# A change to a kernel

A Trainium2 kernel in Tile for eight cores. Each change is traced through the code before it is run; then its result is given, and at the end why.

## The reference

~~~python
import numpy as np
import jax
import jax.numpy as jnp
def _softmax(x, axis=-1):
    return jax.nn.softmax(x, axis=axis)
def _gelu(x):
    return jax.nn.gelu(x, approximate=True)
def _silu(x):
    return jax.nn.silu(x)
def _sigmoid(x):
    return jax.nn.sigmoid(x)
def _layernorm(x, axis=-1, eps=1e-05):
    m = jnp.mean(x, axis=axis, keepdims=True)
    v = jnp.var(x, axis=axis, keepdims=True)
    return (x - m) / jnp.sqrt(v + eps)
def _scatter_add(tgt, idx, src, axis=0):
    return tgt.at[idx].add(src)
def _segment_sum(src, seg, n):
    return jax.ops.segment_sum(src, seg, n)
kernel_name = 'mk_sandwich_d1_jaxref_r8_29403e'
def setup_float32(seed: int=0):
    np.random.seed(seed)
    _w = jnp.asarray
    def _L0_attn_setup():
        import jax, jax.numpy as jnp
        import numpy as np
        import math
        B, L, D, H = (32, 64, 512, 32)
        HD = D // H
        key = jax.random.key(0)
        ks = jax.random.split(key, 9)
        s = 1.0 / math.sqrt(D)
        return {'x': jax.random.normal(ks[0], (B, L, D), jnp.float32), 'Wq': jax.random.normal(ks[1], (D, D), jnp.float32) * s, 'bq': jax.random.normal(ks[2], (D,), jnp.float32) * s, 'Wk': jax.random.normal(ks[3], (D, D), jnp.float32) * s, 'bk': jax.random.normal(ks[4], (D,), jnp.float32) * s, 'Wv': jax.random.normal(ks[5], (D, D), jnp.float32) * s, 'bv': jax.random.normal(ks[6], (D,), jnp.float32) * s, 'Wo': jax.random.normal(ks[7], (D, D), jnp.float32) * s, 'bo': jax.random.normal(ks[8], (D,), jnp.float32) * s}
    _L0_attn_in = _L0_attn_setup()
    def _L0_ffn_setup():
        import jax, jax.numpy as jnp
        import numpy as np
        THRESH_FACTOR = 0.7
        def _bitlinear(x, w, scale):
            w_abs = jnp.abs(w)
            thr = jnp.mean(w_abs) * THRESH_FACTOR
            wq = jnp.sign(w) * (w_abs > thr).astype(w.dtype)
            w_scaled = wq * scale
            return jnp.einsum('bsd,od->bso', x, w_scaled)
        key = jax.random.key(0)
        k1, k2, k3, k4 = jax.random.split(key, 4)
        dim, hidden = (512, 2048)
        x = jax.random.normal(k1, (2, 256, dim), dtype=jnp.float32)
        gate_w = jax.random.normal(k2, (hidden, dim), dtype=jnp.float32) / np.sqrt(dim)
        up_w = jax.random.normal(k3, (hidden, dim), dtype=jnp.float32) / np.sqrt(dim)
        down_w = jax.random.normal(k4, (dim, hidden), dtype=jnp.float32) / np.sqrt(hidden)
        return {'x': x, 'gate_w': gate_w, 'gate_scale': jnp.ones((hidden, 1), jnp.float32), 'up_w': up_w, 'up_scale': jnp.ones((hidden, 1), jnp.float32), 'down_w': down_w, 'down_scale': jnp.ones((dim, 1), jnp.float32)}
    _L0_ffn_in = _L0_ffn_setup()
    _d = {'L0_attn_x': _L0_attn_in['x'], 'L0_attn_Wq': _L0_attn_in['Wq'], 'L0_attn_bq': _L0_attn_in['bq'], 'L0_attn_Wk': _L0_attn_in['Wk'], 'L0_attn_bk': _L0_attn_in['bk'], 'L0_attn_Wv': _L0_attn_in['Wv'], 'L0_attn_bv': _L0_attn_in['bv'], 'L0_attn_Wo': _L0_attn_in['Wo'], 'L0_attn_bo': _L0_attn_in['bo'], 'L0_ffn_gate_w': _L0_ffn_in['gate_w'], 'L0_ffn_gate_scale': _L0_ffn_in['gate_scale'], 'L0_ffn_up_w': _L0_ffn_in['up_w'], 'L0_ffn_up_scale': _L0_ffn_in['up_scale'], 'L0_ffn_down_w': _L0_ffn_in['down_w'], 'L0_ffn_down_scale': _L0_ffn_in['down_scale']}
    _x0 = _d['L0_attn_x']
    _d['L0_attn_x'] = jax.random.normal(jax.random.fold_in(jax.random.key(0), 1), (2, 512, 512), dtype=_x0.dtype)
    del _x0
    return _d
def reference_float32(L0_attn_x, L0_attn_Wq, L0_attn_bq, L0_attn_Wk, L0_attn_bk, L0_attn_Wv, L0_attn_bv, L0_attn_Wo, L0_attn_bo, L0_ffn_gate_w, L0_ffn_gate_scale, L0_ffn_up_w, L0_ffn_up_scale, L0_ffn_down_w, L0_ffn_down_scale):
    def _L0_attn_ref(x, Wq, bq, Wk, bk, Wv, bv, Wo, bo):
        import jax, jax.numpy as jnp
        import numpy as np
        import math
        B, L, D, H = (32, 64, 512, 32)
        HD = D // H
        b, l, d = x.shape
        h, hd = (H, HD)
        q = (x @ Wq.T + bq).reshape(b, l, h, hd).transpose(0, 2, 1, 3)
        k = (x @ Wk.T + bk).reshape(b, l, h, hd).transpose(0, 2, 1, 3)
        v = (x @ Wv.T + bv).reshape(b, l, h, hd).transpose(0, 2, 1, 3)
        scores = jnp.einsum('bhqd,bhkd->bhqk', q, k) / math.sqrt(hd)
        causal = jnp.tril(jnp.ones((l, l), bool))
        scores = jnp.where(causal, scores, -jnp.inf)
        att = jax.nn.softmax(scores, axis=-1)
        out = jnp.einsum('bhqk,bhkd->bhqd', att, v)
        out = out.transpose(0, 2, 1, 3).reshape(b, l, d)
        return out @ Wo.T + bo
    def _L0_ffn_ref(x, gate_w, gate_scale, up_w, up_scale, down_w, down_scale):
        import jax, jax.numpy as jnp
        import numpy as np
        THRESH_FACTOR = 0.7
        def _bitlinear(x, w, scale):
            w_abs = jnp.abs(w)
            thr = jnp.mean(w_abs) * THRESH_FACTOR
            wq = jnp.sign(w) * (w_abs > thr).astype(w.dtype)
            w_scaled = wq * scale
            return jnp.einsum('bsd,od->bso', x, w_scaled)
        gate = _bitlinear(x, gate_w, gate_scale)
        up = _bitlinear(x, up_w, up_scale)
        hidden = jax.nn.silu(gate) * up
        out = _bitlinear(hidden, down_w, down_scale)
        return out
    x = L0_attn_x
    x = x + _layernorm(_L0_attn_ref(_layernorm(x, axis=-1), L0_attn_Wq, L0_attn_bq, L0_attn_Wk, L0_attn_bk, L0_attn_Wv, L0_attn_bv, L0_attn_Wo, L0_attn_bo), axis=-1)
    x = x + _layernorm(_L0_ffn_ref(_layernorm(x, axis=-1), L0_ffn_gate_w, L0_ffn_gate_scale, L0_ffn_up_w, L0_ffn_up_scale, L0_ffn_down_w, L0_ffn_down_scale), axis=-1)
    return x
_drawn_inputs = setup_float32
def setup_float32(seed=0):
    import zlib
    import numpy as np
    out = dict(_drawn_inputs(seed))
    spreads = {'L0_ffn_gate_scale': (1.0, 0.2),
     'L0_ffn_up_scale': (1.0, 0.2),
     'L0_ffn_down_scale': (1.0, 0.2)}
    factors = {}
    for name, (base, spread) in spreads.items():
        noise = np.random.default_rng([zlib.crc32(name.encode()), seed]).standard_normal(out[name].shape)
        drawn = base * np.exp(spread * noise) if base else spread * noise
        out[name] = jnp.asarray(drawn.astype(out[name].dtype))
    for name, factor in factors.items():
        out[name] = (out[name] * factor).astype(out[name].dtype)
    return out
def setup_inputs():
    return {k: jnp.asarray(v).astype(jnp.bfloat16) for k, v in setup_float32(0).items()}
def reference(**inputs):
    out = reference_float32(**{k: v.astype(jnp.float32) for k, v in inputs.items()})
    return jax.tree.map(lambda v: v.astype(jnp.bfloat16), out)
~~~

## The kernel

This version passes the check below.

~~~python
import concourse.bass as bass
from concourse import mybir
BF = mybir.dt.bfloat16
F32 = mybir.dt.float32
I32 = mybir.dt.int32
ET = mybir.EngineType
ALU = mybir.AluOpType
ACTF = mybir.ActivationFunctionType
AX = mybir.AxisListType
RG = [list(range(8))]
ALL = ("core_a", "core_b", "hbm")
HG = ("core_b", "hbm")
BIG = -1.0e30
SAFE = 75.0
def input_shard_spec():
    return {
        "L0_attn_x": (None, ALL, None),
        "L0_attn_Wq": (HG, None), "L0_attn_bq": (HG,),
        "L0_attn_Wk": (HG, None), "L0_attn_bk": (HG,),
        "L0_attn_Wv": (HG, None), "L0_attn_bv": (HG,),
        "L0_attn_Wo": (ALL, None),
        "L0_ffn_gate_w": (ALL, None), "L0_ffn_gate_scale": (ALL, None),
        "L0_ffn_up_w": (ALL, None), "L0_ffn_up_scale": (ALL, None),
        "L0_ffn_down_w": (None, ALL),
    }
def kernel(tc, ins, outs):
    nc = tc.nc
    out = outs[0]
    V, A, T, G, S = nc.vector, nc.scalar, nc.tensor, nc.gpsimd, nc.sync
    with (
        tc.sbuf_pool(name="const", bufs=1) as cp,
        tc.sbuf_pool(name="sb", bufs=1) as sb,
        tc.sbuf_pool(name="work", bufs=2) as wk,
        tc.psum_pool(name="ps_s", bufs=2) as ps_s,
        tc.psum_pool(name="ps_o", bufs=1) as ps_o,
        tc.psum_pool(name="ps_m", bufs=2) as ps_m,
    ):
        man = tc.manual_schedule(engines={ET.Pool, ET.SP, ET.PE, ET.Activation, ET.DVE})
        man.__enter__()
        x = sb.tile([128, 512], BF, name="x")
        S.dma_start(out=x[:], in_=ins["L0_attn_x"].rearrange("b t d -> (b t) d"))
        A.preload_act_table_set("natural_log_exp_and_others")
        wqkv = sb.tile([128, 3, 512], BF, name="wqkv")
        for i, n in enumerate(("Wk", "Wq", "Wv")):
            S.dma_start(out=wqkv[:, i, :], in_=ins["L0_attn_" + n][:, :])
        gw = sb.tile([128, 2, 512], BF, name="gw")
        S.dma_start(out=gw[:], in_=ins["L0_ffn_gate_w"].rearrange("(t p) d -> p t d", p=128))
        uw = sb.tile([128, 2, 512], BF, name="uw")
        S.dma_start(out=uw[:], in_=ins["L0_ffn_up_w"].rearrange("(t p) d -> p t d", p=128))
        dw = sb.tile([128, 4, 256], BF, name="dw")
        S.dma_start(out=dw[:], in_=ins["L0_ffn_down_w"].rearrange("(t p) d -> p t d", p=128))
        vecs = cp.tile([128, 1], BF, name="vecs")
        with nc.allow_non_contiguous_dma("small vector"):
            S.dma_start(out=vecs[:, 0:1], in_=ins["L0_attn_bq"].rearrange("(p o) -> p o", o=1))
        bvr = cp.tile([1, 128], BF, name="bvr")
        S.dma_start(out=bvr[:], in_=ins["L0_attn_bv"].rearrange("(o d) -> o d", o=1))
        wo = sb.tile([64, 512], BF, name="wo")
        S.dma_start(out=wo[:], in_=ins["L0_attn_Wo"][:, :])
        scg = cp.tile([128, 2, 256], BF, name="scg")
        for i, n in enumerate(("gate", "up")):
            S.dma_start(out=scg[:, i, :],
                        in_=ins["L0_ffn_%s_scale" % n].rearrange("h o -> (o h)").partition_broadcast(128))
        scd = cp.tile([128, 512], BF, name="scd")
        S.dma_start(out=scd[:], in_=ins["L0_ffn_down_scale"].rearrange("h o -> (o h)").partition_broadcast(128))
        bor = cp.tile([1, 512], BF, name="bor")
        S.dma_start(out=bor[:], in_=ins["L0_attn_bo"].rearrange("(o d) -> o d", o=1))
        xh = []
        for h in range(2):
            t = sb.tile([64, 512], BF, name="xh%d" % h)
            for b in range(2):
                S.dma_start(out=t[32 * b:32 * b + 32, :], in_=ins["L0_attn_x"][b, 32 * h:32 * h + 32, :])
            xh.append(t)
        idn = cp.tile([128, 128], BF, name="idn")
        G.memset(idn[:], 1.0)
        G.affine_select(out=idn[:], in_=idn[:], compare_op=ALU.is_equal, fill=0.0, base=0,
                        pattern=[[-1, 128]], channel_multiplier=1)
        maskq = cp.tile([128, 128], BF, name="maskq")
        G.memset(maskq[:], 0.0)
        G.affine_select(out=maskq[:], in_=maskq[:], compare_op=ALU.is_ge, fill=BIG, base=0,
                        pattern=[[-1, 128]], channel_multiplier=1)
        maskk = cp.tile([128, 128], BF, name="maskk")
        G.memset(maskk[:], 0.0)
        G.affine_select(out=maskk[:], in_=maskk[:], compare_op=ALU.is_ge, fill=BIG, base=0,
                        pattern=[[1, 128]], channel_multiplier=-1)
        epst = cp.tile([128, 1], F32, name="epst")
        V.memset(epst[:], 1e-5)
        nhalf = cp.tile([128, 1], F32, name="nhalf")
        V.memset(nhalf[:], -0.5)
        onesf = cp.tile([128, 128], F32, name="onesf")
        V.memset(onesf[:], 1.0 / (2048 * 512))
        ones = cp.tile([128, 128], BF, name="ones")
        V.memset(ones[:], 1.0)
        sl = sb.tile([128, 2, 2, 256], BF, name="sl")
        V.memset(sl[:], 0.0)
        dpat = cp.tile([128, 2, 32], BF, name="dpat")
        V.memset(dpat[:], 0.0)
        for a in range(2):
            V.memset(dpat[:, a, 16 * a:16 * a + 16], 1.0)
        vz = sb.tile([128, 4, 4, 2, 32], BF, name="vz")
        V.memset(vz[:], 0.0)
        xg = sb.tile([128, 4, 8, 64], BF, name="xg")
        ms_all = sb.tile([128, 8, 3], F32, name="ms_all")
        og = [sb.tile([128, 8, 32], BF, name="og%d" % h) for h in range(2)]
        wgu = [[sb.tile([128, 8, 4, 128], BF, name="wgu%d%d" % (t, g)) for g in range(2)] for t in range(2)]
        wdn = [sb.tile([128, 8, 512], BF, name="wdn%d" % t) for t in range(2)]
        wot = sb.tile([128, 8, 4, 64], BF, name="wot")
        fin = [sb.tile([64, 8, 512], BF, name="fin%d" % h) for h in range(2)]
        cc_ctx = tc.collective(replica_groups=RG, sems=13,
                               shared_outs=[xg[:], ms_all[:], wot[:]] + [o[:] for o in og] + [f[:] for f in fin]
                               + [w[:] for r in wgu for w in r] + [w[:] for w in wdn])
        cc = cc_ctx.__enter__()
        sem = list(cc.sems)
        def gather(dst, src):
            n = dst
            nd = len(src.shape) - 1
            ax = " ".join("abc"[:nd])
            s = sem.pop()
            if nd > 1:
                dst = dst.rearrange("p r %s -> p r (%s)" % (ax, ax))
                src = src.rearrange("p %s -> p (%s)" % (ax, ax))
            cc.remote_dma_broadcast_einops(dst, src, remote_sem=s, repeat="R p f -> S p R f")
            cc.wait_inc(s, 16, acquire=[n])
        dm = cp.tile([128, 2, 8, 64], BF, name="dm")
        G.memset(dm[:], 1.0)
        for h in range(2):
            G.affine_select(out=dm[:, h].rearrange("p g (r t) -> p g r t", r=2),
                            in_=dm[:, h].rearrange("p g (r t) -> p g r t", r=2), compare_op=ALU.is_ge, fill=0.0,
                            base=32 * h, pattern=[[0, 8], [64, 2], [1, 32]], channel_multiplier=-1)
        def stats(src, nm):
            st = wk.tile([src.shape[0], 6], F32, name=nm + "st")
            V.bn_stats(out=st[:], in_=src)
            mv = wk.tile([src.shape[0], 2], F32, name=nm + "mv")
            V.bn_aggr(out=mv[:], in_=st[:])
            return mv
        mv = stats(x[:], "l1")
        pm = cp.tile([128, 2], F32, name="pm")
        V.reduce_sum(out=pm[:], in_=idn[:].rearrange("p (j a d) -> p a j d", j=4, a=2), axis=AX.XY)
        pmq = cp.tile([128, 2], F32, name="pmq")
        V.tensor_scalar(out=pmq[:], in0=pm[:], scalar1=0.25, scalar2=None, op0=ALU.mult)
        hself = cp.tile([128, 8], F32, name="hself")
        V.reduce_sum(out=hself[:], in_=idn[:].rearrange("p (h d) -> p h d", h=8), axis=AX.X)
        hsel = cp.tile([128, 8], BF, name="hsel")
        V.tensor_copy(out=hsel[:], in_=hself[:])
        lnv = wk.tile([128, 1], F32, name="lnv")
        A.activation(out=lnv[:], in_=mv[:, 1:2], func=ACTF.Ln, bias=epst[:])
        rs1 = wk.tile([128, 1], F32, name="rs1")
        A.activation(out=rs1[:], in_=lnv[:], func=ACTF.Exp, scale=-0.5)
        xn = sb.tile([128, 512], BF, name="xn")
        V.tensor_scalar(out=xn[:], in0=x[:], scalar1=mv[:, 0:1], scalar2=rs1[:], op0=ALU.subtract, op1=ALU.mult)
        wT = sb.tile([128, 3, 4, 128], BF, name="wT")
        def w_transpose(i, cpy):
            tq = ps_m.tile([128, 4, 128], BF, name="tq", tag="m")
            for k in range(4):
                T.transpose(tq[:, k, :], wqkv[:, i, 128 * k:128 * k + 128], idn[:])
            cpy(out=wT[:, i, :, :], in_=tq[:])
        def warm(n):
            wm = ps_m.tile([128, 512], F32, name="wm", tag="m")
            for _ in range(n):
                T.matmul(wm[:], lhsT=idn[:], rhs=wT[:, 0].rearrange("p k c -> p (k c)"), start=True, stop=True)
        w_transpose(0, A.copy)
        xnt = sb.tile([128, 8, 4, 64], BF, name="xnt")
        tps = [ps_s.tile([128, 3 if i == 0 else 1, 128], BF, name="tp%d" % i, tag="s") for i in range(2)]
        for k in range(4):
            T.transpose(tps[k // 3][:, k % 3, :], xn[:, 128 * k:128 * k + 128], idn[:])
        for b in range(2):
            for i, (cpy, k0, k1) in enumerate(((V.tensor_copy, 0, 3), (A.copy, 3, 4))):
                cpy(out=xnt[:, 4 * b:4 * b + 4, k0:k1, :],
                    in_=tps[i][:, :, 64 * b:64 * b + 64].unsqueeze(1).broadcast_to([128, 4, k1 - k0, 64]))
        s = sem.pop()
        cc.remote_dma_broadcast_einops(xg[:], xnt[:], remote_sem=s, rearrange="R p S k t -> S p k R t")
        cc.wait_inc(s, 16, acquire=[xg[:]])
        w_transpose(1, A.copy)
        w_transpose(2, V.tensor_copy)
        msum = sb.tile([128, 3], F32, name="msum")
        for i, w in enumerate((gw, uw)):
            junk = wk.tile([128, 1024], BF, name="junk")
            A.activation(out=junk[:], in_=w[:].rearrange("p a b -> p (a b)"), func=ACTF.Abs,
                         accum_out=msum[:, i:i + 1])
        raw = [sb.tile([128, 2, 4, 128], BF, name="raw%d" % t) for t in range(3)]
        def raw_gu(t, cpy, pool=ps_s, tag="s"):
            tr = pool.tile([128, 2, 4, 128], BF, name="tr", tag=tag)
            for g, w in enumerate((gw, uw)):
                for k in range(4):
                    T.transpose(tr[:, g, k, :], w[:, t, 128 * k:128 * k + 128], idn[:])
            cpy(out=raw[t][:], in_=tr[:])
        V.tensor_reduce(out=msum[:, 2:3], in_=dw[:].rearrange("p a b -> p (a b)"), axis=AX.X, op=ALU.add,
                        apply_absolute_value=True)
        gather(ms_all[:], msum[:])
        raw_gu(0, V.tensor_copy)
        wot_s = sb.tile([128, 4, 64], BF, name="wot_s")
        tw = ps_m.tile([128, 4, 64], BF, name="tw", tag="m")
        for k in range(4):
            T.transpose(tw[:, k, :], wo[:, 128 * k:128 * k + 128], idn[0:64, 0:64])
        V.tensor_copy(out=wot_s[:], in_=tw[:])
        gather(wot[:], wot_s[:])
        bqf = cp.tile([128, 1], F32, name="bqf")
        V.tensor_copy(out=bqf[:], in_=vecs[:])
        warm(6)
        qz = sb.tile([128, 2, 512], BF, name="qz")
        qT = sb.tile([128, 512], BF, name="qT")
        kT = sb.tile([128, 512], BF, name="kT")
        sq = sb.tile([128, 2, 512], BF, name="sq")
        pk = [ps_m.tile([128, 256], F32, name="pk%d" % i, tag="m") for i in range(2)]
        pq = [ps_o.tile([128, 256], F32, name="pq%d" % i, tag="po%d" % i) for i in range(2)]
        for i in range(2):
            for k in range(4):
                T.matmul(pk[i][:], lhsT=wT[:, 0, k, :], rhs=xg[:, k, 4 * i:4 * i + 4, :].rearrange("p r t -> p (r t)"),
                         start=(k == 0), stop=(k == 3))
        A.copy(out=kT[:, 0:256], in_=pk[0][:])
        V.tensor_copy(out=kT[:, 256:512], in_=pk[1][:])
        V.tensor_tensor(out=sq[:, 1, :], in0=kT[:], in1=kT[:], op=ALU.mult)
        for i in range(2):
            for k in range(4):
                T.matmul(pq[i][:], lhsT=wT[:, 1, k, :],
                         rhs=xg[:, k, :, 32 * i:32 * i + 32], start=(k == 0), stop=(k == 3))
        A.activation(out=qT[:, 0:256], in_=pq[0][:], func=ACTF.Identity, bias=bqf[:])
        V.tensor_scalar(out=qT[:, 256:512], in0=pq[1][:], scalar1=bqf[:], scalar2=None, op0=ALU.add)
        V.tensor_tensor(out=sq[:, 0, :], in0=qT[:], in1=qT[:], op=ALU.mult)
        for a in range(2):
            V.tensor_scalar(out=qz[:, a, :], in0=qT[:], scalar1=pmq[:, a:a + 1], scalar2=None, op0=ALU.mult)
        pn = ps_m.tile([128, 2, 4, 8], F32, name="pn", tag="m")
        for i in (1, 0):
            for t in range(4):
                T.matmul(pn[:, i, t, :], lhsT=sq[:, i, 128 * t:128 * t + 128], rhs=hsel[:], start=True, stop=True)
        nmx = sb.tile([128, 2], BF, name="nmx")
        V.tensor_reduce(out=nmx[:], in_=pn[:].rearrange("p i t h -> p i (t h)"), axis=AX.X, op=ALU.max)
        pb = ps_m.tile([1, 2, 128], BF, name="pb", tag="m")
        for i in range(2):
            T.transpose(pb[:, i, :], nmx[:, i:i + 1], idn[:])
        pms = ps_s.tile([128, 24], F32, name="pms", tag="s")
        T.matmul(pms[:], lhsT=onesf[:], rhs=ms_all[:].rearrange("p r c -> p (r c)"), start=True, stop=True)
        bmx = sb.tile([1, 2], F32, name="bmx")
        V.tensor_reduce(out=bmx[:], in_=pb[:], axis=AX.X, op=ALU.max)
        flag = sb.tile([1, 1], I32, name="flag")
        V.tensor_scalar(out=flag[:], in0=bmx[:, 0:1], scalar1=bmx[:, 1:2], scalar2=0.98 * 16.0 * SAFE * SAFE,
                        op0=ALU.mult, op1=ALU.is_gt)
        mean = sb.tile([128, 3], F32, name="mean")
        V.reduce_sum(out=mean[:], in_=pms[:].rearrange("p (r c) -> p c r", r=8), axis=AX.X)
        thr = sb.tile([128, 2, 3], F32, name="thr")
        for s_ in range(2):
            V.tensor_scalar(out=thr[:, s_, :], in0=mean[:], scalar1=(0.7 if s_ == 0 else -0.7), scalar2=None,
                            op0=ALU.mult)
        fv = nc.values_load(flag[0:1, 0:1], engines=[ET.PE, ET.Activation, ET.DVE], min_val=0, max_val=1,
                            skip_runtime_bounds_check_because="flag is 0 or 1 by construction")
        with tc.If(fv > 0):
            slow_attention(nc, cp, sb, wk, ps_s, ps_o, ps_m, idn, ones, qz, kT, vz, dpat, sl, maskq, maskk)
        def ternary(src, i, sc, dst):
            gt = wk.tile([128, 512], BF, name="gt")
            V.tensor_scalar(out=gt[:], in0=src, scalar1=thr[:, 0, i:i + 1], scalar2=None, op0=ALU.is_gt)
            lt = wk.tile([128, 512], BF, name="lt")
            V.tensor_scalar(out=lt[:], in0=src, scalar1=thr[:, 1, i:i + 1], scalar2=None, op0=ALU.is_lt)
            V.tensor_tensor(out=gt[:], in0=gt[:], in1=lt[:], op=ALU.subtract)
            V.tensor_tensor(out=dst, in0=gt[:].rearrange("p (k c) -> p k c", k=4), in1=sc, op=ALU.mult)
        def quant_gu(t, g):
            w = sb.tile([128, 4, 128], BF, name="wgus%d%d" % (t, g))
            ternary(raw[t][:, g].rearrange("p k c -> p (k c)"), g,
                    scg[:, g:g + 1, 128 * t:128 * t + 128].broadcast_to([128, 4, 128]), w[:])
            return w
        def quant_dn(t):
            w = sb.tile([128, 512], BF, name="wdns%d" % t)
            ternary(raw[2][:, t].rearrange("p k c -> p (k c)"), 2,
                    scd[:].rearrange("p (k c) -> p k c", k=4), w[:].rearrange("p (k c) -> p k c", k=4))
            return w
        def segs(u):
            if u < 2:
                return [(u, 0, 0), (u, 1, 256)]
            return [(a, kb, 256 * a + 128 * (kb - 2)) for a in range(2) for kb in (2, 3)]
        po = [None, None]
        units = [(h, jp, u) for h in range(2) for jp in range(2) for u in range(3)]
        sps, pts = {}, {}
        def s_unit(i):
            h, jp, u = units[i]
            ps = ps_s.tile([128, 2, 512], F32, name="ps", tag="s")
            for (a, kb, o) in segs(u):
                n = 256 - 64 * kb
                for jj in range(2):
                    g = slice(32 * (2 * jp + jj), 32 * (2 * jp + jj) + 32)
                    T.matmul(ps[:, jj, o:o + n], lhsT=kT[g, 128 * kb:128 * kb + 128],
                             rhs=qz[g, a, 256 * h + 64 * kb:256 * h + 256], start=True, stop=True,
                             tile_position=(g.start, 0))
            sps[i] = ps
        def e_unit(i):
            h, jp, u = units[i]
            ps = sps.pop(i)
            pt = wk.tile([128, 2, 512], BF, name="pt", bufs=4)
            if u < 2:
                A.activation(out=pt[:, :, 0:448], in_=ps[:, :, 0:448], func=ACTF.Exp)
                blk = pt[:].rearrange("p j (g c) -> p (j g) c", c=256)[:, :, 0:64]
            else:
                A.activation(out=pt[:].rearrange("p j (g c) -> p j g c", c=256)[:, :, :, 0:192],
                             in_=ps[:].rearrange("p j (g c) -> p j g c", c=256)[:, :, :, 0:192], func=ACTF.Exp)
                blk = pt[:].rearrange("p j (g c) -> p (j g) c", c=128)[:, :, 0:64]
            V.tensor_tensor(out=blk, in0=blk, in1=dm[:, h, 0:blk.shape[1], :], op=ALU.mult)
            pts[i] = pt
        def pv_unit(i):
            h, jp, u = units[i]
            pt = pts.pop(i)
            if jp == 0 and u == 0:
                po[h] = ps_o.tile([128, 2, 256], F32, name="po%d" % h)
                T.matmul(po[h][:].rearrange("p a q -> p (a q)"), lhsT=idn[:],
                         rhs=sl[:, h].rearrange("p a q -> p (a q)"), start=True, stop=False, skip_group_check=True)
            for (a, kb, o) in segs(u):
                n = 256 - 64 * kb
                for jj in range(2):
                    last = (u == 2 and a == 1 and kb == 3)
                    c0 = 64 * jp + 32 * jj
                    c1 = 64 * (1 - jp) + 32 * jj
                    T.matmul(po[h][c0:c0 + 32, 0, 64 * kb:256], lhsT=vz[:, kb, 2 * jp + jj, a, :],
                             rhs=pt[:, jj, o:o + n], start=False, stop=last, tile_position=(0, c0),
                             skip_group_check=True)
                    T.matmul(po[h][c1:c1 + 32, 1, 64 * kb:256], lhsT=dpat[:, a, :],
                             rhs=pt[:, jj, o:o + n], start=False, stop=last, tile_position=(0, c1),
                             skip_group_check=True)
        def normalise(h):
            lnd = wk.tile([128, 256], F32, name="lnd")
            A.activation(out=lnd[:], in_=po[h][:, 1, :], func=ACTF.Ln)
            rec = wk.tile([128, 256], F32, name="rec")
            A.activation(out=rec[:], in_=lnd[:], func=ACTF.Exp, scale=-1.0)
            ot = sb.tile([128, 256], BF, name="ot%d" % h)
            for i in range(2):
                r0, r1 = 64 * i, 64 * (1 - i)
                V.tensor_tensor(out=ot[r0:r0 + 64, :], in0=po[h][r0:r0 + 64, 0, :], in1=rec[r1:r1 + 64, :],
                                op=ALU.mult)
            s = sem.pop()
            cc.remote_dma_broadcast_einops(og[h][:], ot[:].rearrange("p (s t) -> p s t", s=8), remote_sem=s,
                                           rearrange="R p S f -> S p R f")
            cc.wait_inc(s, 16, acquire=[og[h][:]])
        def rstd(mv, nm):
            ve = wk.tile([64, 1], F32, name=nm + "ve")
            V.tensor_scalar(out=ve[:], in0=mv[:, 1:2], scalar1=1e-5, scalar2=None, op0=ALU.add)
            rs = wk.tile([64, 1], F32, name=nm + "rs")
            G.tensor_tensor(out=rs[:], in0=ve[:], in1=nhalf[0:64, :], op=ALU.pow)
            return rs
        def proj_mm(h):
            pp = ps_m.tile([64, 512], F32, name="pp", tag="m")
            for b in range(2):
                T.matmul(pp[32 * b:32 * b + 32, :], lhsT=ones[0:1, 0:32], rhs=bor[:], start=True, stop=False,
                         tile_position=(0, 32 * b), skip_group_check=True)
            for k in range(4):
                for b in range(2):
                    T.matmul(pp[32 * b:32 * b + 32, :], lhsT=og[h][:, 4 * b + k, :], rhs=wot[:, :, k, :],
                             start=False, stop=(k == 3), tile_position=(0, 32 * b), skip_group_check=True)
            return pp
        def ln2(h, pp):
            mv = stats(pp[:], "l2")
            return mv, rstd(mv, "l2")
        def ln2_apply(h, pp, mv, rs):
            x1 = sb.tile([64, 512], F32, name="x1%d" % h)
            V.tensor_scalar(out=x1[:], in0=pp[:], scalar1=mv[:, 0:1], scalar2=rs[:], op0=ALU.subtract, op1=ALU.mult)
            V.tensor_tensor(out=x1[:], in0=x1[:], in1=xh[h][:], op=ALU.add)
            return x1
        def ln3(h, x1):
            mv = stats(x1[:], "l3")
            return mv, rstd(mv, "l3")
        def ln3_apply(h, x1, mv, rs):
            xn2 = sb.tile([64, 512], BF, name="xn2%d" % h)
            V.tensor_scalar(out=xn2[:], in0=x1[:], scalar1=mv[:, 0:1], scalar2=rs[:], op0=ALU.subtract, op1=ALU.mult)
            xT = sb.tile([128, 4, 64], BF, name="xT%d" % h)
            t2 = ps_m.tile([128, 4, 64], BF, name="t2", tag="m")
            for k in range(4):
                T.transpose(t2[:, k, :], xn2[:, 128 * k:128 * k + 128], idn[0:64, 0:64])
            V.tensor_copy(out=xT[:], in_=t2[:])
            return xT
        hid = [sb.tile([128, 16, 64], BF, name="hid%d" % h) for h in range(2)]
        def up_mm(h, xT, u):
            t, q = u // 2, u % 2
            pg = ps_s.tile([128, 2, 512], F32, name="pg", tag="s")
            for g in range(2):
                for i in range(4):
                    for k in range(4):
                        T.matmul(pg[:, g, 64 * i:64 * i + 64], lhsT=wgu[t][g][:, 4 * q + i, k, :],
                                 rhs=xT[:, k, :], start=(k == 0), stop=(k == 3))
            return pg
        def up_act(h, pg, u):
            sg = wk.tile([128, 256], F32, name="sg")
            A.activation(out=sg[:], in_=pg[:, 0, 0:256], func=ACTF.Silu)
            V.tensor_tensor(out=hid[h][:, 4 * u:4 * u + 4, :].rearrange("p a b -> p (a b)"),
                            in0=pg[:, 1, 0:256], in1=sg[:], op=ALU.mult)
        def down_mm(h):
            pd = ps_m.tile([128, 512], F32, name="pd", tag="m")
            for u in range(8):
                for t in range(2):
                    T.matmul(pd[64 * t:64 * t + 64, :], lhsT=hid[h][:, 8 * t + u, :], rhs=wdn[t][:, u, :],
                             start=(u == 0), stop=(u == 7), tile_position=(0, 64 * t), skip_group_check=True)
            return pd
        def finish(h, pd, x1):
            ya = wk.tile([64, 512], F32, name="ya")
            A.copy(out=ya[:], in_=pd[64:128, :])
            V.tensor_tensor(out=ya[:], in0=pd[0:64, :], in1=ya[:], op=ALU.add)
            mv = stats(ya[:], "l4")
            rs = rstd(mv, "l4")
            y = wk.tile([64, 512], F32, name="y")
            V.tensor_scalar(out=y[:], in0=ya[:], scalar1=mv[:, 0:1], scalar2=rs[:], op0=ALU.subtract, op1=ALU.mult)
            yo = sb.tile([64, 512], BF, name="yo%d" % h)
            V.tensor_tensor(out=yo[:], in0=y[:], in1=x1[:], op=ALU.add)
            gather(fin[h][:], yo[:])
        st = {}
        def raw_dn():
            tr = ps_m.tile([128, 2, 4, 128], BF, name="trd", tag="m")
            for t in range(2):
                for d in range(4):
                    T.transpose(tr[:, t, d, :], dw[:, d, 128 * t:128 * t + 128], idn[:])
            V.tensor_copy(out=raw[2][:], in_=tr[:])
        s_unit(0)
        pv = ps_m.tile([128, 4, 128], F32, name="pv", tag="m")
        for t in range(4):
            for k in range(4):
                T.matmul(pv[:, t, :], lhsT=xg[:, k, 2 * t:2 * t + 2, :].rearrange("p r t -> p (r t)"),
                         rhs=wT[:, 2, k, :], start=(k == 0), stop=False)
            T.matmul(pv[:, t, :], lhsT=ones[0:1, :], rhs=bvr[:], start=False, stop=True)
        s_unit(1)
        gather(wgu[0][0][:], quant_gu(0, 0)[:])
        for a in range(2):
            V.tensor_copy(out=vz[:, :, :, a, 16 * a:16 * a + 16],
                          in_=pv[:].rearrange("p t (j a d) -> p t j a d", j=4, a=2)[:, :, :, a, :])
        for i in range(12):
            e_unit(i)
            if i == 0:
                gather(wgu[0][1][:], quant_gu(0, 1)[:])
            if i + 2 < 12:
                s_unit(i + 2)
            pv_unit(i)
            if i == 1:
                raw_gu(1, V.tensor_copy, ps_m, "m")
            if i == 2:
                gather(wgu[1][0][:], quant_gu(1, 0)[:])
            if i == 3:
                st["w11"] = quant_gu(1, 1)
            if i == 4:
                raw_dn()
            if i == 5:
                st["d0"] = quant_dn(0)
            if i not in (1, 4, 10):
                warm(1)
            if i == 7:
                normalise(0)
                gather(wgu[1][1][:], st["w11"][:])
            if i == 8:
                st["d1"] = quant_dn(1)
            if i == 10:
                pp0 = proj_mm(0)
        mr = ln2(0, pp0)
        normalise(1)
        gather(wdn[0][:], st["d0"][:])
        gather(wdn[1][:], st["d1"][:])
        A.preload_act_table(ACTF.Silu)
        x10 = ln2_apply(0, pp0, *mr)
        mr = ln3(0, x10)
        xT0 = ln3_apply(0, x10, *mr)
        pg = {}
        pg[0] = up_mm(0, xT0, 0)
        pp1 = proj_mm(1)
        mr = ln2(1, pp1)
        pg[1] = up_mm(0, xT0, 1)
        up_act(0, pg[0], 0)
        up_act(0, pg[1], 1)
        pg[2] = up_mm(0, xT0, 2)
        x11 = ln2_apply(1, pp1, *mr)
        mr = ln3(1, x11)
        up_act(0, pg[2], 2)
        pg[3] = up_mm(0, xT0, 3)
        up_act(0, pg[3], 3)
        xT1 = ln3_apply(1, x11, *mr)
        for u in range(2):
            up_act(1, up_mm(1, xT1, u), u)
        pd0 = down_mm(0)
        for u in range(2, 4):
            up_act(1, up_mm(1, xT1, u), u)
        finish(0, pd0, x10)
        finish(1, down_mm(1), x11)
        cc_ctx.__exit__(None, None, None)
        for h in range(2):
            for b in range(2):
                S.dma_start(out=out[b].rearrange("(r h t) f -> h t r f", h=2, t=32)[h],
                            in_=fin[h][32 * b:32 * b + 32, :, :])
        man.__exit__(None, None, None)
def slow_attention(nc, cp, sb, wk, ps_s, ps_o, ps_m, idn, ones, qz, kT, vz, dpat, sl, maskq, maskk):
    V, A, T = nc.vector, nc.scalar, nc.tensor
    qn = sb.tile([128, 2, 512], BF, name="qn")
    for h in range(2):
        V.tensor_copy(out=qn[:].rearrange("p a (r h t) -> p a r h t", r=8, h=2)[:, :, :, h, :],
                      in_=qz[:, :, 256 * h:256 * h + 256].rearrange("p a (r t) -> p a r t", r=8))
    sel = sb.tile([128, 2, 128], BF, name="sel")
    selc = sb.tile([128, 2], F32, name="selc")
    V.reduce_sum(out=selc[:], in_=idn[:].rearrange("p (j c) -> p c j", j=4)[:, 0:2, :], axis=AX.X)
    for a in range(2):
        V.tensor_scalar(out=sel[:, a, :], in0=ones[:], scalar1=selc[:, a:a + 1], scalar2=None, op0=ALU.mult)
    mpad = sb.tile([128, 4, 128], BF, name="mpad")
    V.memset(mpad[:], 0.0)
    nmT = sb.tile([128, 512], BF, name="nmT")
    for qt in range(4):
        w = 128 * (qt + 1)
        for j in range(4):
            ss = ps_s.tile([128, 2, 512], F32, name="ss", tag="s")
            for a in range(2):
                T.matmul(ss[:, a, 0:w], lhsT=qn[32 * j:32 * j + 32, a, 128 * qt:128 * qt + 128],
                         rhs=kT[32 * j:32 * j + 32, 0:w], start=True, stop=False, tile_position=(32 * j, 0))
                T.matmul(ss[:, a, w - 128:w], lhsT=idn[:], rhs=maskq[:], start=False, stop=True)
            V.tensor_reduce(out=mpad[:, qt, 32 * j:32 * j + 2], in_=ss[:, :, 0:w], axis=AX.X,
                            op=ALU.max, negate=True)
        tm = ps_m.tile([128, 128], BF, name="tm", tag="m")
        T.transpose(tm[:], mpad[:, qt, :], idn[:])
        V.tensor_copy(out=nmT[:, 128 * qt:128 * qt + 128], in_=tm[:])
    for jp in range(2):
        pb = ps_o.tile([128, 512], F32, name="pslow%d" % jp, tag="po%d" % jp)
        units = [(a, kb) for a in range(2) for kb in range(4)]
        for (a, kb) in units:
            n = 512 - 128 * kb
            ps = ps_s.tile([128, 2, 512], F32, name="ps", tag="s")
            pt = wk.tile([128, 2, 512], BF, name="pt", bufs=4)
            for jj in range(2):
                g = slice(32 * (2 * jp + jj), 32 * (2 * jp + jj) + 32)
                T.matmul(ps[:, jj, 0:n], lhsT=kT[g, 128 * kb:128 * kb + 128], rhs=qn[g, a, 128 * kb:512],
                         start=True, stop=False, tile_position=(g.start, 0))
                T.matmul(ps[:, jj, 0:n], lhsT=sel[g, a, :], rhs=nmT[g, 128 * kb:512], start=False, stop=False,
                         tile_position=(g.start, 0))
                T.matmul(ps[:, jj, 0:128], lhsT=idn[:], rhs=maskk[:], start=False, stop=True)
            A.activation(out=pt[:, :, 0:n], in_=ps[:, :, 0:n], func=ACTF.Exp)
            for jj in range(2):
                st, la = (a == 0 and kb == 0), (a == 1 and kb == 3)
                T.matmul(pb[32 * jj:32 * jj + 32, 128 * kb:512], lhsT=vz[:, kb, 2 * jp + jj, a, :], rhs=pt[:, jj, 0:n],
                         start=st, stop=la, tile_position=(0, 32 * jj), skip_group_check=True)
                T.matmul(pb[64 + 32 * jj:96 + 32 * jj, 128 * kb:512], lhsT=dpat[:, a, :], rhs=pt[:, jj, 0:n],
                         start=st, stop=la, tile_position=(0, 64 + 32 * jj), skip_group_check=True)
        rec = wk.tile([128, 512], F32, name="srec")
        V.reciprocal(out=rec[64:128, :], in_=pb[64:128, :])
        for h in range(2):
            V.tensor_tensor(
                out=sl[64 * jp:64 * jp + 64, h, 0, :].rearrange("p (r t) -> p r t", r=8),
                in0=pb[0:64, :].rearrange("p (r h t) -> p r h t", r=8, h=2)[:, :, h, :],
                in1=rec[64:128, :].rearrange("p (r h t) -> p r h t", r=8, h=2)[:, :, h, :], op=ALU.mult)
    V.memset(sl[:, :, 1, :], 1.0)
    V.memset(qz[:], 0.0)
    V.memset(vz[:], 0.0)
    V.memset(dpat[:], 0.0)
~~~

## The check

Each version is built for the chip and then run in the instruction-level simulator with its race detector on. The run must end, and the outputs must be finite and agree with the reference within bounds. A version can fail by a data race, a semaphore race, a deadlock, NaN or inf, wrong values, a read of memory that it has not written, or a refusal by the build. The simulator fills memory that was never written with NaN and refuses most reads of bytes that still belong to an earlier tile. Tile gives a tile its slot at its first write; tiles of one tag take their slots in the order in which the code first writes them, while other ready work may be reordered; a deadlock over slots is found when the kernel is built. The race detector takes semaphore waits and drains, with what follows from them, as order. Queue order serves between TensorE's matmuls and transposes, except in the row-tile case below; on another engine it does not order a compute instruction's write after an earlier compute instruction's read, whatever the distance. It also counts as data races, when nothing orders them, two engines on one PSUM bank and 32-partition quadrant, reads included; two matmuls from different row tiles of one tiling mode into one bank and quadrant; and two Pool instructions in which different Q7 cores both read or both write the same 16 partitions, the cores being counted from each operand's start partition. A wait on an engine's compute instruction covers its earlier compute instructions. Most reads of SBUF or PSUM bytes last written under another tensor's name are refused, padding included.

## Change 1, to the kernel above

~~~diff
--- before.py
+++ after.py
@@ -232,7 +232,7 @@
         bmx = sb.tile([1, 2], F32, name="bmx")
         V.tensor_reduce(out=bmx[:], in_=pb[:], axis=AX.X, op=ALU.max)
         flag = sb.tile([1, 1], I32, name="flag")
-        V.tensor_scalar(out=flag[:], in0=bmx[:, 0:1], scalar1=bmx[:, 1:2], scalar2=0.98 * 16.0 * SAFE * SAFE,
+        V.tensor_scalar(out=flag[:], in0=bmx[:, 0:1], scalar1=bmx[:, 1:2], scalar2=0.0,
                         op0=ALU.mult, op1=ALU.is_gt)
         mean = sb.tile([128, 3], F32, name="mean")
         V.reduce_sum(out=mean[:], in_=pms[:].rearrange("p (r c) -> p c r", r=8), axis=AX.X)
@@ -242,8 +242,9 @@
                             op0=ALU.mult)
         fv = nc.values_load(flag[0:1, 0:1], engines=[ET.PE, ET.Activation, ET.DVE], min_val=0, max_val=1,
                             skip_runtime_bounds_check_because="flag is 0 or 1 by construction")
+        slow_sem = tc.alloc_semaphore("slow")
         with tc.If(fv > 0):
-            slow_attention(nc, cp, sb, wk, ps_s, ps_o, ps_m, idn, ones, qz, kT, vz, dpat, sl, maskq, maskk)
+            slow_attention(nc, tc, slow_sem, sb, ps_s, ps_o, ps_m, idn, ones, qz, kT, vz, dpat, sl, maskq, maskk)
         def ternary(src, i, sc, dst):
             gt = wk.tile([128, 512], BF, name="gt")
             V.tensor_scalar(out=gt[:], in0=src, scalar1=thr[:, 0, i:i + 1], scalar2=None, op0=ALU.is_gt)
@@ -474,62 +475,90 @@
                 S.dma_start(out=out[b].rearrange("(r h t) f -> h t r f", h=2, t=32)[h],
                             in_=fin[h][32 * b:32 * b + 32, :, :])
         man.__exit__(None, None, None)
-def slow_attention(nc, cp, sb, wk, ps_s, ps_o, ps_m, idn, ones, qz, kT, vz, dpat, sl, maskq, maskk):
+def slow_attention(nc, tc, sem, sb, ps_s, ps_o, ps_m, idn, ones, qz, kT, vz, dpat, sl, maskq, maskk):
     V, A, T = nc.vector, nc.scalar, nc.tensor
     qn = sb.tile([128, 2, 512], BF, name="qn")
-    for h in range(2):
-        V.tensor_copy(out=qn[:].rearrange("p a (r h t) -> p a r h t", r=8, h=2)[:, :, :, h, :],
-                      in_=qz[:, :, 256 * h:256 * h + 256].rearrange("p a (r t) -> p a r t", r=8))
     sel = sb.tile([128, 2, 128], BF, name="sel")
     selc = sb.tile([128, 2], F32, name="selc")
-    V.reduce_sum(out=selc[:], in_=idn[:].rearrange("p (j c) -> p c j", j=4)[:, 0:2, :], axis=AX.X)
-    for a in range(2):
-        V.tensor_scalar(out=sel[:, a, :], in0=ones[:], scalar1=selc[:, a:a + 1], scalar2=None, op0=ALU.mult)
     mpad = sb.tile([128, 4, 128], BF, name="mpad")
-    V.memset(mpad[:], 0.0)
     nmT = sb.tile([128, 512], BF, name="nmT")
-    for qt in range(4):
-        w = 128 * (qt + 1)
-        for j in range(4):
-            ss = ps_s.tile([128, 2, 512], F32, name="ss", tag="s")
+    spt = sb.tile([128, 2, 512], BF, name="spt")
+    rec = sb.tile([128, 512], F32, name="srec")
+    ss = ps_s.tile([128, 2, 512], F32, name="ss", tag="s")
+    tm = ps_m.tile([128, 128], BF, name="tm", tag="m")
+    pb = [ps_o.tile([128, 512], F32, name="pslow%d" % jp, tag="po%d" % jp) for jp in range(2)]
+    count = [0]
+    def step(eng, *fs):
+        if count[0]:
+            eng.wait_ge(sem, count[0])
+        for f in fs:
+            last = f()
+        last.then_inc(sem, 1)
+        count[0] += 1
+    done = {}
+    with tc.tile_critical(name="slow", done=done):
+        for h in range(2):
+            step(V, lambda: V.tensor_copy(
+                out=qn[:].rearrange("p a (r h t) -> p a r h t", r=8, h=2)[:, :, :, h, :],
+                in_=qz[:, :, 256 * h:256 * h + 256].rearrange("p a (r t) -> p a r t", r=8)))
+        step(V, lambda: V.reduce_sum(out=selc[:], in_=idn[:].rearrange("p (j c) -> p c j", j=4)[:, 0:2, :], axis=AX.X))
+        for a in range(2):
+            step(V, lambda: V.tensor_scalar(out=sel[:, a, :], in0=ones[:], scalar1=selc[:, a:a + 1], scalar2=None,
+                                            op0=ALU.mult))
+        step(V, lambda: V.memset(mpad[:], 0.0))
+        for qt in range(4):
+            w = 128 * (qt + 1)
+            for j in range(4):
+                g = slice(32 * j, 32 * j + 32)
+                step(T, *[f for a in range(2) for f in (
+                    lambda a=a: T.matmul(ss[:, a, 0:w], lhsT=qn[g, a, 128 * qt:128 * qt + 128], rhs=kT[g, 0:w],
+                                         start=True, stop=False, tile_position=(32 * j, 0)),
+                    lambda a=a: T.matmul(ss[:, a, w - 128:w], lhsT=idn[:], rhs=maskq[:], start=False, stop=True))])
+                step(V, lambda: V.tensor_reduce(out=mpad[:, qt, 32 * j:32 * j + 2], in_=ss[:, :, 0:w], axis=AX.X,
+                                                op=ALU.max, negate=True))
+            step(T, lambda: T.transpose(tm[:], mpad[:, qt, :], idn[:]))
+            step(V, lambda: V.tensor_copy(out=nmT[:, 128 * qt:128 * qt + 128], in_=tm[:]))
+        for jp in range(2):
             for a in range(2):
-                T.matmul(ss[:, a, 0:w], lhsT=qn[32 * j:32 * j + 32, a, 128 * qt:128 * qt + 128],
-                         rhs=kT[32 * j:32 * j + 32, 0:w], start=True, stop=False, tile_position=(32 * j, 0))
-                T.matmul(ss[:, a, w - 128:w], lhsT=idn[:], rhs=maskq[:], start=False, stop=True)
-            V.tensor_reduce(out=mpad[:, qt, 32 * j:32 * j + 2], in_=ss[:, :, 0:w], axis=AX.X,
-                            op=ALU.max, negate=True)
-        tm = ps_m.tile([128, 128], BF, name="tm", tag="m")
-        T.transpose(tm[:], mpad[:, qt, :], idn[:])
-        V.tensor_copy(out=nmT[:, 128 * qt:128 * qt + 128], in_=tm[:])
-    for jp in range(2):
-        pb = ps_o.tile([128, 512], F32, name="pslow%d" % jp, tag="po%d" % jp)
-        units = [(a, kb) for a in range(2) for kb in range(4)]
-        for (a, kb) in units:
-            n = 512 - 128 * kb
-            ps = ps_s.tile([128, 2, 512], F32, name="ps", tag="s")
-            pt = wk.tile([128, 2, 512], BF, name="pt", bufs=4)
-            for jj in range(2):
-                g = slice(32 * (2 * jp + jj), 32 * (2 * jp + jj) + 32)
-                T.matmul(ps[:, jj, 0:n], lhsT=kT[g, 128 * kb:128 * kb + 128], rhs=qn[g, a, 128 * kb:512],
-                         start=True, stop=False, tile_position=(g.start, 0))
-                T.matmul(ps[:, jj, 0:n], lhsT=sel[g, a, :], rhs=nmT[g, 128 * kb:512], start=False, stop=False,
-                         tile_position=(g.start, 0))
-                T.matmul(ps[:, jj, 0:128], lhsT=idn[:], rhs=maskk[:], start=False, stop=True)
-            A.activation(out=pt[:, :, 0:n], in_=ps[:, :, 0:n], func=ACTF.Exp)
-            for jj in range(2):
-                st, la = (a == 0 and kb == 0), (a == 1 and kb == 3)
-                T.matmul(pb[32 * jj:32 * jj + 32, 128 * kb:512], lhsT=vz[:, kb, 2 * jp + jj, a, :], rhs=pt[:, jj, 0:n],
-                         start=st, stop=la, tile_position=(0, 32 * jj), skip_group_check=True)
-                T.matmul(pb[64 + 32 * jj:96 + 32 * jj, 128 * kb:512], lhsT=dpat[:, a, :], rhs=pt[:, jj, 0:n],
-                         start=st, stop=la, tile_position=(0, 64 + 32 * jj), skip_group_check=True)
-        rec = wk.tile([128, 512], F32, name="srec")
-        V.reciprocal(out=rec[64:128, :], in_=pb[64:128, :])
-        for h in range(2):
-            V.tensor_tensor(
-                out=sl[64 * jp:64 * jp + 64, h, 0, :].rearrange("p (r t) -> p r t", r=8),
-                in0=pb[0:64, :].rearrange("p (r h t) -> p r h t", r=8, h=2)[:, :, h, :],
-                in1=rec[64:128, :].rearrange("p (r h t) -> p r h t", r=8, h=2)[:, :, h, :], op=ALU.mult)
-    V.memset(sl[:, :, 1, :], 1.0)
-    V.memset(qz[:], 0.0)
-    V.memset(vz[:], 0.0)
-    V.memset(dpat[:], 0.0)
+                for kb in range(4):
+                    n = 512 - 128 * kb
+                    q = slice(128 * kb, 512)
+                    fs = []
+                    for jj in range(2):
+                        p = 32 * (2 * jp + jj)
+                        g = slice(p, p + 32)
+                        fs += [
+                            lambda g=g, p=p, jj=jj: T.matmul(
+                                ss[:, jj, 0:n], lhsT=kT[g, 128 * kb:128 * kb + 128], rhs=qn[g, a, q],
+                                start=True, stop=False, tile_position=(p, 0)),
+                            lambda g=g, p=p, jj=jj: T.matmul(
+                                ss[:, jj, 0:n], lhsT=sel[g, a, :], rhs=nmT[g, q], start=False, stop=False,
+                                tile_position=(p, 0)),
+                            lambda jj=jj: T.matmul(ss[:, jj, 0:128], lhsT=idn[:], rhs=maskk[:], start=False, stop=True)]
+                    step(T, *fs)
+                    step(A, lambda: A.activation(out=spt[:, :, 0:n], in_=ss[:, :, 0:n], func=ACTF.Exp))
+                    st, la = (a == 0 and kb == 0), (a == 1 and kb == 3)
+                    fs = []
+                    for jj in range(2):
+                        fs += [
+                            lambda jj=jj: T.matmul(
+                                pb[jp][32 * jj:32 * jj + 32, q], lhsT=vz[:, kb, 2 * jp + jj, a, :],
+                                rhs=spt[:, jj, 0:n], start=st, stop=la, tile_position=(0, 32 * jj),
+                                skip_group_check=True),
+                            lambda jj=jj: T.matmul(
+                                pb[jp][64 + 32 * jj:96 + 32 * jj, q], lhsT=dpat[:, a, :],
+                                rhs=spt[:, jj, 0:n], start=st, stop=la, tile_position=(0, 64 + 32 * jj),
+                                skip_group_check=True)]
+                    step(T, *fs)
+            step(V, lambda: V.reciprocal(out=rec[64:128, :], in_=pb[jp][64:128, :]))
+            for h in range(2):
+                step(V, lambda: V.tensor_tensor(
+                    out=sl[64 * jp:64 * jp + 64, h, 0, :].rearrange("p (r t) -> p r t", r=8),
+                    in0=pb[jp][0:64, :].rearrange("p (r h t) -> p r h t", r=8, h=2)[:, :, h, :],
+                    in1=rec[64:128, :].rearrange("p (r h t) -> p r h t", r=8, h=2)[:, :, h, :], op=ALU.mult))
+        step(V, lambda: V.memset(sl[:, :, 1, :], 1.0))
+        step(V, lambda: V.memset(qz[:], 0.0))
+        step(V, lambda: V.memset(vz[:], 0.0))
+        step(V, lambda: V.memset(dpat[:], 0.0))
+        done[(sem, count[0])] = [t[:] for t in (qn, sel, selc, mpad, nmT, spt, rec, ss, tm, pb[0], pb[1], qz, vz,
+                                                dpat, sl, kT, idn, ones, maskq, maskk)]
~~~

### Trace

1. The diff, in order.
 - `scalar2` of `flag` goes from `0.98 * 16.0 * SAFE * SAFE` to `0.0`; this touches `flag`, `fv` and `tc.If(fv > 0)`.
 - `slow_sem` is allocated, and the call takes `tc` and `slow_sem` in place of `cp`, `wk` and `ps_o`'s old position.
 - `slow_attention` creates its tiles up front. `spt` and `srec` move to `sb`. There is one `ss` (tag "s"), one `tm` (tag "m") and two `pb` (tags "po0", "po1").
 - `step` chains every group on one semaphore inside `tc.tile_critical`.
 - `done[(sem, count[0])]` lists the tiles handed back.

2. The flag. `sq` holds squares of q and k, and `pn` sums 16 of them per head. `nmx` and `bmx` are maxima of those sums, so both are positive on the random input. The product compared with `is_gt` against 0.0 gives 1. The branch that the old threshold guarded with 0.98*16*5625 = 88200 is now entered on every core. Its numbers therefore reach the output.

3. Can the semaphore be met by different increments? `step` waits for `count[0]`, runs its group and increments once on the last instruction.
 - V steps before the query loop: 2 copies, 1 reduce, 2 scalars, 1 memset = 6.
 - Each `qt` adds 4*2+2 = 10, so the count is 46 after four.
 - Each `jp` adds 8*3+1+2 = 27, giving 100; the last four memsets give 104.
 
 Every wait names the total of all earlier steps, and each increment comes only after the wait before it. No value is reachable by another route. This closes on the single chain.

4. Does the last instruction of a T group stand for the others? The Trainium skill's TensorE page says matmuls start and finish in program order, so a single increment on the last one is sound. The V and A groups have one instruction each. Each V step waits for the previous V step's increment, so `selc` into `sel` and `rec` into `sl` have the wait that a same-engine dependency needs.

5. PSUM row tiles and banks. `ss` is 4 KiB, two banks.
 - With qt=0, j=0: `ss[:, 0, 0:128]` is written by row tile 0 (K=32), then by a full-array `idn` matmul. These are two tiling modes, not two row tiles of one mode.
 - j=1 comes only after V has reduced the bank and T has waited.
 - In the second phase jj=0 and jj=1 use row tiles 32*(2jp) and 32*(2jp)+32, but write banks 0 and 1 separately.
 - In `pb[jp]`, the four matmuls go to quadrants 0, 2, 1, 3, all from row 0. Their first trip (a=0, kb=0) has `start=True` over all 512 columns, and the later ones accumulate over 384, 256 and 128. No group clears another's bits.
 
 Reads by A and V are between semaphore waits. No bank conflict appears.

6. Are bytes written before they are read? For qt=0, w=128, both halves of `ss` are written for 0:128 and read for 0:128; for qt=3, w=512, likewise. `mpad` is zeroed and then filled at columns 32j, 32j+1, and the transpose fills all of `tm`. `nmT` is complete after qt=3. `spt[:, :, 0:n]` is written and read with the same n. `rec` is written and read at 64:128. The late-bound names in the lambdas are used at once by `step`, so they hold the current trip. All closed.

7. Slots and space. Tag "s" last held `pms`, read by the `mean` reduction before the `If`. "po0" and "po1" held `pq`, drained into `qT`. "m" held `pn` and the 1-partition `pb`, both reduced. One new tile per PSUM tag, with two for `ps_o`'s two tags, needs no slot that a later instruction must free. In SBUF, 2 KiB each for `spt` and `srec` balances the two `wk` slots of the old `srec`.

8. Edges of the critical section. Does T read `kT`, `maskq` and `idn` ordered after A and Pool wrote them? T's first group waits for 6, behind V's entry. How entry waits are placed for a critical section is not shown by a printed line. On exit, `done` names every tile used, `vz`, `qz`, `sl` and `dpat` among them, so later readers have count 104 to wait for. Nothing printed leaves an access out.

9. Operands. The final `tensor_tensor` has one PSUM input and one SBUF input, so the two-SBUF-quadrant rule and the single-PSUM-input rule both hold. The bf16 transpose into `tm` has even, aligned runs.

10. What does the slow path multiply the probabilities by? `lhsT=vz[:, kb, 2 * jp + jj, a, :]`. The writers of `vz` are `V.memset(vz[:], 0.0)` at the top, and `V.tensor_copy(out=vz[:, :, :, a, 16 * a:16 * a + 16], in_=pv[:]...)`. The second stands after `s_unit(0)`, well below `tc.If(fv > 0)`. `man` schedules all five engines by hand and in code order, and `pv` itself is not computed until then. Inside the branch `vz` is therefore all zeros: initialised, legal to read, but not V.

11. Following it. `pb[jp][0:64]` is 0 in all columns. `pb[jp][64:128]` comes from `dpat` and is a positive softmax sum, so `rec` is finite and `sl[:, h, 0, :]` = 0*rec = 0. Then `sl[:, :, 1, :]` is 1 and `qz`, `vz`, `dpat` are zeroed. After the branch, the copy from `pv` fills `vz` with real V. That undoes the zeroing by which the fast loop was meant to add nothing.

12. The fast loop then: `qz` = 0 gives scores 0, `pt` = exp(0) = 1, masked causally by `dm`. `po[h]` numerators become 0 plus the plain sum of V over keys up to the query. Denominators are 1 + 0, since `dpat` is zero. `Ln(1)` = 0 and `rec` = 1, so no NaN. Query 0 gets v0, which is right; query 255 gets a sum of 256 V rows with equal weights instead of the softmax average.

13. Could `_layernorm` hide this? It removes a common scale per token, but real scores have spread near 1, so exp weights are far from equal; the sum also multiplies the V bias by the key count while `bo` stays single. The direction of the vector changes, and the error passes into x and the FFN at unit scale.

14. Weighing. The semaphore chain, banks and initialisation close; the critical section's entry waits and `done` handling remain the only uncertain part. The zero `vz` inside a branch now always taken is certain on every schedule and gives finite, wrong attention. The forecast is a completed run whose values miss the reference.

Verdict before the run: it gives wrong values (chance of passing: 4 in 100).

### Result

The version gave wrong values.

~~~text
AssertionError: relative error 7.442643e-01 > 2e-2
assert 0.7442643440576807 < 0.02
~~~

## Trying a fix

Step 10 found this fault, and step 11 its second half. The relative error of 0.744 against 2e-2 belongs to a finished run whose `flag` is 1 through `scalar2=0.0`: `vz` is zero inside the branch and is refilled from `pv` after it. The repair must put both `pv` and its copy before `tc.If`.

~~~diff
--- before.py
+++ after.py
@@ -241,4 +241,13 @@
             V.tensor_scalar(out=thr[:, s_, :], in0=mean[:], scalar1=(0.7 if s_ == 0 else -0.7), scalar2=None,
                             op0=ALU.mult)
+        pv = ps_m.tile([128, 4, 128], F32, name="pv", tag="m")
+        for t in range(4):
+            for k in range(4):
+                T.matmul(pv[:, t, :], lhsT=xg[:, k, 2 * t:2 * t + 2, :].rearrange("p r t -> p (r t)"),
+                         rhs=wT[:, 2, k, :], start=(k == 0), stop=False)
+            T.matmul(pv[:, t, :], lhsT=ones[0:1, :], rhs=bvr[:], start=False, stop=True)
+        for a in range(2):
+            V.tensor_copy(out=vz[:, :, :, a, 16 * a:16 * a + 16],
+                          in_=pv[:].rearrange("p t (j a d) -> p t j a d", j=4, a=2)[:, :, :, a, :])
         fv = nc.values_load(flag[0:1, 0:1], engines=[ET.PE, ET.Activation, ET.DVE], min_val=0, max_val=1,
                             skip_runtime_bounds_check_because="flag is 0 or 1 by construction")
@@ -404,15 +413,6 @@
             V.tensor_copy(out=raw[2][:], in_=tr[:])
         s_unit(0)
-        pv = ps_m.tile([128, 4, 128], F32, name="pv", tag="m")
-        for t in range(4):
-            for k in range(4):
-                T.matmul(pv[:, t, :], lhsT=xg[:, k, 2 * t:2 * t + 2, :].rearrange("p r t -> p (r t)"),
-                         rhs=wT[:, 2, k, :], start=(k == 0), stop=False)
-            T.matmul(pv[:, t, :], lhsT=ones[0:1, :], rhs=bvr[:], start=False, stop=True)
         s_unit(1)
         gather(wgu[0][0][:], quant_gu(0, 0)[:])
-        for a in range(2):
-            V.tensor_copy(out=vz[:, :, :, a, 16 * a:16 * a + 16],
-                          in_=pv[:].rearrange("p t (j a d) -> p t j a d", j=4, a=2)[:, :, :, a, :])
         for i in range(12):
             e_unit(i)
~~~

The slow path now multiplies by real V, and its final zeroing of `vz` stands, so the fast loop adds nothing to `sl`. No PSUM space is added: `pv` takes the slot of the already reduced `pn`, and `tm` then takes that of `pb`. The masks, maxima and column order of the slow path recount correctly. The main risks are a numeric slip that zero V hid and slot handling at the branch. Chance of passing: 86 in 100.

The patched version passed the check.

The run confirms the values with the branch taken on the checked inputs; the patched version was not run on a chip. It cures the fault and keeps `scalar2=0.0`. It gives up `s_unit(0)` ahead of the `pv` matmuls, and the copy into `vz` now stands before `fv`. With `pv` and its copy above `s_unit(0)`, the `tc.If` block could instead move below them. The moved matmuls and the moved copy were not tested apart.

## Why change 1 failed

A fallback must run after its operands are produced, and what it zeroes must stay zero while the main path still runs. Both rules come from the kernel's own code order under `man`. Before the change the original kernel had the same order, and only the threshold of 88200 kept the test inputs, it appears, out of the branch. A chip would compute wrong values too, since the code order alone decides it.

The trace in hindsight. The forecast was right, and by the real cause. Step 10 decided it, with steps 11 and 12 carrying it to the sum of V rows. The patched version bears this out: it passed with the threshold still at 0.0, once the copy stood before the branch.

Step 1 is false in "`ps_o`'s old position": `tc` and `slow_sem` replace `cp` and `wk`, and `ps_o` stays the sixth argument. Step 5 is false in "the later ones accumulate over 384, 256 and 128": the trip a=1, kb=0 also accumulates, over 512 columns. Step 10's list of the writers of `vz` is incomplete: it leaves out the `V.memset(vz[:], 0.0)` at the end of the branch, which step 11 then counts; the zero that the slow matmuls read is unaffected.

The counts 6, 46, 100 and 104 and the threshold 88200 recount correctly.

Step 8 left the entry waits of the critical section open. Neither run reported a race there. The copy into `vz` adds no test of them: it runs on V before the section, and T's first group waits for an increment that V makes after it. That speaks for the simulator only.

To carry over. When a change makes a guarded fallback run always, check that every operand it reads is already computed at the branch, and that no line rewrites a buffer the fallback zeroes to switch off the main path before that path has last read it.
